# A change to a kernel

A Trainium2 kernel in Tile for eight cores. Each change is traced through the code before it is run; then its result is given, and at the end why.

## The inputs

From the reference program:

~~~python
kernel_name = 'mk_flamingo_gated_d1_seqx_r4_825e32'
~~~

The reference program's inputs, by name, type and shape, before any split over the cores:

~~~text
x: bfloat16 [4, 512, 512]
ctx_1024: bfloat16 [4, 512, 256]
g_xattn: bfloat16 [1]
g_ffn: bfloat16 [1]
L0_xattn_Wq: bfloat16 [128, 256]
L0_xattn_bq: bfloat16 [128]
L0_xattn_Wk: bfloat16 [128, 256]
L0_xattn_bk: bfloat16 [128]
L0_ffn_W_up: bfloat16 [2048, 512]
L0_ffn_W_gate: bfloat16 [2048, 512]
L0_ffn_W_down: bfloat16 [512, 2048]
~~~

## The kernel

This version passes the check below.

~~~python
import ml_dtypes
import numpy as np
import concourse.bass as bass
import concourse.tile as tile
from concourse import mybir
from concourse.libnrt import PhysicalAddress, get_dma_mask_from_physical, logical_to_physical_core_id
F32 = mybir.dt.float32
BF16 = mybir.dt.bfloat16
U16 = mybir.dt.uint16
ALU = mybir.AluOpType
ACT = mybir.ActivationFunctionType
AX = mybir.AxisListType
ET = mybir.EngineType
G8 = [list(range(8))]
NW = 2048 * 512
def input_shard_spec():
    b = ("core_a", "core_b")
    e = ("core_a", "core_b", "hbm")
    return {
        "x": (b, "hbm", None),
        "ctx_1024": (b, None, None),
        "L0_ffn_W_up": (e, None),
        "L0_ffn_W_gate": (e, None),
        "L0_ffn_W_down": (None, e),
    }
def kernel(tc, ins, outs):
    with (
        tc.sbuf_pool(name="sb", bufs=1) as sb,
        tc.psum_pool(name="ps", bufs=1) as pp,
        tc.manual_schedule(engines={ET.PE, ET.Activation, ET.DVE, ET.Pool, ET.SP}),
    ):
        _body(tc, ins, outs, sb, pp)
def _body(tc, ins, outs, sb, pp):
    nc = tc.nc
    V, S, PE = nc.vector, nc.scalar, nc.tensor
    out = outs[0][:, :, :].flatten_outer_dims()
    x_in = ins["x"][:, :, :].flatten_outer_dims()
    ctx_in = ins["ctx_1024"][:, :, :].flatten_outer_dims()
    def T(shape, dt, name):
        return sb.tile(shape, dt, name=name)
    def PB(k, shape, dt=F32):
        return pp.tile(shape, dt, name=f"bank{k}", tag=f"bank{k}")
    zw = T([128, 128], BF16, "zw")
    V.memset(zw[:], 0.0)
    ident = T([128, 128], BF16, "ident")
    V.memset(ident[:], 1.0)
    nc.gpsimd.affine_select(out=ident[:], in_=ident[:], compare_op=ALU.is_equal, fill=0.0, base=0, pattern=[[-1, 128]], channel_multiplier=1)
    wraw = T([128, 3, 1024], BF16, "wraw")
    xs = T([128, 2, 512], BF16, "xs")
    cs = T([128, 4, 256], BF16, "cs")
    wqk = T([128, 2, 256], BF16, "wqk")
    bqk = T([128, 2], BF16, "bqk")
    gg = T([128, 2], BF16, "gg")
    for k in range(2):
        nc.sync.dma_start(out=cs[:, 2 * k:2 * k + 2], in_=ctx_in[k * 256:(k + 1) * 256].rearrange("(t p) c -> p t c", p=128))
    nc.sync.dma_start(out=wqk[:, 1], in_=ins["L0_xattn_Wk"][:, :])
    nc.sync.dma_start(out=wqk[:, 0], in_=ins["L0_xattn_Wq"][:, :])
    nc.sync.dma_start(out=xs[:], in_=x_in.rearrange("(t p) d -> p t d", p=128))
    nc.sync.dma_start(out=wraw[:, 0].rearrange("p (j d) -> p j d", j=2), in_=ins["L0_ffn_W_up"][:, :].rearrange("(j p) d -> p j d", p=128))
    nc.gpsimd.dma_start(out=bqk[:, 1:2], in_=ins["L0_xattn_bk"][:].unsqueeze(1))
    nc.gpsimd.dma_start(out=gg[:, 0:1], in_=ins["g_xattn"][:].unsqueeze(0).to_broadcast([128, 1]))
    nc.gpsimd.dma_start(out=bqk[:, 0:1], in_=ins["L0_xattn_bq"][:].unsqueeze(1))
    nc.gpsimd.dma_start(out=gg[:, 1:2], in_=ins["g_ffn"][:].unsqueeze(0).to_broadcast([128, 1]))
    nc.sync.dma_start(out=wraw[:, 1].rearrange("p (j d) -> p j d", j=2), in_=ins["L0_ffn_W_gate"][:, :].rearrange("(j p) d -> p j d", p=128))
    nc.sync.dma_start(out=wraw[:, 2].rearrange("p (t e) -> p t e", t=4), in_=ins["L0_ffn_W_down"][:, :].rearrange("(t p) e -> p t e", p=128))
    S.preload_act_table_set("natural_log_exp_and_others")
    stat_all = T([128, 9, 2, 2], BF16, "stat_all")
    stat_d = T([128, 9, 2], BF16, "stat_d")
    w_all = [[T([128, 8, 4, 128], BF16, f"w_all{m}{j}") if m + j else None for j in range(2)] for m in range(2)]
    w_first = [T([128, 8, 256], BF16, f"w_first{c}") for c in range(2)]
    wd_all = [T([128, 8, 512], BF16, f"wd_all{j}") for j in range(2)]
    o_all = [T([128, 8, n], BF16, f"o_all{k}") for k, n in enumerate((256, 256, 256, 256))]
    with tc.collective(
        replica_groups=G8,
        shared_outs=[stat_all[:, 0:8], stat_d[:, 0:8], w_first[0][:], w_first[1][:]] + [w_all[m][j][:] for m in range(2) for j in range(2) if m + j] + [t[:] for t in wd_all] + [t[:] for t in o_all],
        sems=13,
    ) as cc:
        def bcast(k, dst, src, pat="R p f -> S p R f"):
            n = cc.remote_dma_broadcast_einops(dst, src, remote_sem=cc.sems[k], repeat=pat)
            cc.wait_inc(cc.sems[k], n, acquire=[dst])
        onesb = T([128, 128], BF16, "onesb")
        V.memset(onesb[:], 1.0)
        invd = T([128, 128], BF16, "invd")
        V.memset(invd[:], 1.0 / 512)
        unit = T([128, 128], BF16, "unit")
        V.memset(unit[:], 1.0 / NW)
        eps_hi = 1e-8 * NW / 128
        eps_hi, eps_lo = float(np.float32(eps_hi).astype(ml_dtypes.bfloat16)), eps_hi - float(np.float32(eps_hi).astype(ml_dtypes.bfloat16))
        V.memset(stat_all[:, 8, 0], eps_hi)
        V.memset(stat_all[:, 8, 1], eps_lo)
        V.memset(stat_d[:, 8, 0:1], eps_hi)
        V.memset(stat_d[:, 8, 1:2], eps_lo)
        two = T([128, 2], BF16, "two")
        V.memset(two[:, 0:1], 2.0)
        V.memset(two[:, 1:2], -1.0)
        pst = T([128, 2], F32, "pst")
        pair = T([128, 2, 2], BF16, "pair")
        pair_d = T([128, 2], BF16, "pair_d")
        c192 = T([128, 1], F32, "c192")
        V.memset(c192[:], 192.0)
        eps = T([128, 1], F32, "eps")
        V.memset(eps[:], 1e-5)
        wmp = PB(1, [128, 128])
        def warm(n, o=wmp[:]):
            for _ in range(n):
                PE.matmul(o, zw[:], zw[:], start=True, stop=True)
        warm(19)
        cT = T([128, 2, 512], BF16, "cT")
        pc = [PB(3, [128, 512], BF16), PB(4, [128, 512], BF16)]
        for t in range(4):
            for c in range(2):
                PE.transpose(pc[c][:, t * 128:(t + 1) * 128], cs[:, t, c * 128:(c + 1) * 128], ident[:])
        wqkT = T([128, 2, 2, 128], BF16, "wqkT")
        pw = [PB(2, [128, 2, 128], BF16), PB(7, [128, 2, 128], BF16)]
        for m in (1, 0):
            for c in range(2):
                PE.transpose(pw[m][:, c], wqk[:, m, c * 128:(c + 1) * 128], ident[:])
        pxt = PB(0, [128, 4, 256], BF16)
        def xtrans(j, src, dst):
            for t in range(2):
                PE.transpose(dst[:, j, t * 128:(t + 1) * 128], src[:, t, j * 128:(j + 1) * 128], ident[:])
        S.copy(cT[:, 0], pc[0][:])
        V.tensor_copy(cT[:, 1], pc[1][:])
        S.copy(wqkT[:, 1], pw[1][:])
        V.tensor_copy(wqkT[:, 0], pw[0][:])
        bqf = T([128, 2], F32, "bqf")
        xT = T([128, 4, 256], BF16, "xT")
        xhT = T([128, 4, 258], BF16, "xhT")
        nc.gpsimd.memset(xhT[:, :, 256:258], 1.0)
        tg = T([128, 2], F32, "tg")
        def tanh_exp(k):
            S.activation(out=tg[:, k:k + 1], in_=gg[:, k:k + 1], func=ACT.Exp, scale=2.0)
        def tanh_steps(k):
            g = tg[:, k:k + 1]
            V.tensor_scalar(out=g, in0=g, scalar1=1.0, scalar2=None, op0=ALU.add)
            yield
            V.reciprocal(g, g)
            yield
            V.tensor_scalar(out=g, in0=g, scalar1=-2.0, scalar2=1.0, op0=ALU.mult, op1=ALU.add)
            yield
        tanh_exp(0)
        tanh0 = tanh_steps(0)
        warm(6)
        B = [5, 6, 3, 4]
        Bt = [1, 5, 6, 3]
        qkT = T([128, 2, 512], BF16, "qkT")
        pq = [[PB(B[2 - 2 * m + n], [128, 256]) for n in range(2)] for m in range(2)]
        for m in (1, 0):
            for n in range(2):
                for c in range(2):
                    PE.matmul(pq[m][n][:], wqkT[:, m, c], cT[:, c, n * 256:(n + 1) * 256], start=(c == 0), stop=(c == 1))
        for j in range(4):
            xtrans(j, xs, pxt)
        st6 = T([128, 2, 6], F32, "st6")
        mv = T([128, 2, 2], F32, "mv")
        R1 = T([128, 2], F32, "R1")
        xh = T([128, 2, 512], BF16, "xh")
        wabs = T([128, 3, 1024], U16, "wabs")
        wTp = [None] * 3
        def w_abs(m, lo):
            V.tensor_scalar(out=wabs[:, m, lo:], in0=wraw[:, m, lo:].bitcast(U16), scalar1=0x7FFF, scalar2=None, op0=ALU.bitwise_and)
        def w_transpose(m, bank, js=(0, 1)):
            if 0 in js:
                wTp[m] = PB(bank, [128, 1024], BF16)
            for j in js:
                for t in range(4):
                    if m < 2:
                        src = wraw[:, m].rearrange("p (j d) -> p j d", j=2)[:, j, t * 128:(t + 1) * 128]
                    else:
                        src = wraw[:, 2].rearrange("p (t e) -> p t e", t=4)[:, t, j * 128:(j + 1) * 128]
                    PE.transpose(wTp[m][:, (j * 4 + t) * 128:(j * 4 + t + 1) * 128], src, ident[:])
        misc = PB(7, [128, 512])
        def w_sum(m):
            ops = []
            for k in range(8):
                a = wabs[:, m, k * 128:(k + 1) * 128].bitcast(BF16)
                if m == 0 and k < 4:
                    ops += [(wraw[:, m, k * 128:(k + 1) * 128], two[:, 1:2]), (a, two[:, 0:1])]
                else:
                    ops.append((a, onesb[:, 0:1]))
            for k, (a, b) in enumerate(ops):
                PE.matmul(misc[:, m:m + 1], a, b, start=(k == 0), stop=(k == len(ops) - 1))
        def qk_evac(m, n, eng):
            o, b = qkT[:, m, n * 256:(n + 1) * 256], bqf[:, m:m + 1]
            if eng is V:
                V.tensor_scalar(out=o, in0=pq[m][n][:], scalar1=b, scalar2=None, op0=ALU.add)
            else:
                S.activation(out=o, in_=pq[m][n][:], func=ACT.Identity, bias=b)
        for m in (1, 0):
            nc.gpsimd.tensor_copy(bqf[:, m:m + 1], bqk[:, m:m + 1])
        nc.gpsimd.tensor_scalar(out=wabs[:, 0, 0:512].bitcast(BF16), in0=wraw[:, 0, 0:512], scalar1=0.0, scalar2=None, op0=ALU.max)
        w_transpose(0, 2)
        V.bn_stats(out=st6[:, 0], in_=xs[:, 0])
        next(tanh0)
        V.bn_stats(out=st6[:, 1], in_=xs[:, 1])
        next(tanh0)
        qk_evac(1, 0, S)
        qk_evac(1, 1, V)
        qk_evac(0, 0, S)
        for t in range(2):
            V.bn_aggr(out=mv[:, t], in_=st6[:, t])
        next(tanh0)
        S.activation(out=R1[:], in_=mv[:, :, 1], func=ACT.Ln, bias=eps[:])
        S.activation(out=R1[:], in_=R1[:], func=ACT.Exp, scale=-0.5)
        qk_evac(0, 1, S)
        S.copy(xT[:], pxt[:])
        w_abs(0, 512)
        w_abs(1, 0)
        pe = [None] * 4
        pt = [None] * 4
        pS = [None] * 4
        PT = T([128, 4, 4, 128], BF16, "PT")
        nmx = T([128, 4], BF16, "nmx")
        w = T([128, 4], F32, "w")
        y = T([128, 4, 256], BF16, "y")
        def energy(i):
            pe[i] = PB(B[i], [128, 512])
            PE.matmul(pe[i][:], qkT[:, 0, i * 128:(i + 1) * 128], qkT[:, 1], start=True, stop=True)
        def rowmax(i):
            with nc.allow_low_precision("the shift of a softmax"):
                V.tensor_reduce(out=nmx[:, i:i + 1], in_=pe[i][:], axis=AX.X, op=ALU.max, negate=True)
        def energy_t(i):
            pt[i] = PB(Bt[i], [128, 4, 128])
            for j in range(4):
                PE.matmul(pt[i][:, j], qkT[:, 1, j * 128:(j + 1) * 128], qkT[:, 0, i * 128:(i + 1) * 128], start=(j == 0), stop=False)
        def shift(i):
            PE.matmul(pt[i][:], nmx[:, i:i + 1].to_broadcast([128, 128]), ident[:].unsqueeze(1).to_broadcast([128, 4, 128]), start=False, stop=True)
        def expo(i):
            S.activation(out=PT[:, i].rearrange("p a b -> p (a b)"), in_=pt[i][:].rearrange("p a b -> p (a b)"), func=ACT.Exp)
        def xmix(i):
            pS[i] = PB(Bt[i], [128, 258])
            for j in range(4):
                PE.matmul(pS[i][:, 0:257], PT[:, i, j], xhT[:, j, 0:257], start=(j == 0), stop=(j == 3))
        def recip(i):
            V.reciprocal(w[:, i:i + 1], pS[i][:, 256:257])
        def mixed(i):
            V.scalar_tensor_tensor(out=y[:, i], in0=pS[i][:, 0:256], scalar=w[:, i:i + 1], in1=xT[:, i], op0=ALU.mult, op1=ALU.add)
        scl = T([128, 4], F32, "scl")
        inv = T([128, 4], F32, "inv")
        qa = [T([128, 512], BF16, f"qa{k}") for k in range(6)]
        qw = [T([128, 512], BF16, f"qw{k}") for k in range(6)]
        def q_round(m, j, eng, lo=0, hi=512):
            k = m * 2 + j
            src = wTp[m][:, j * 512 + lo:j * 512 + hi]
            if eng is V:
                V.tensor_scalar(out=qa[k][:, lo:hi], in0=src, scalar1=inv[:, m:m + 1], scalar2=192.0, op0=ALU.mult, op1=ALU.add)
            else:
                S.activation(out=qa[k][:, lo:hi], in_=src, func=ACT.Identity, scale=inv[:, m:m + 1], bias=c192[:])
        def q_clip(m, j, lo=0, hi=512):
            k = m * 2 + j
            V.tensor_scalar(out=qa[k][:, lo:hi], in0=qa[k][:, lo:hi], scalar1=193.0, scalar2=191.0, op0=ALU.min, op1=ALU.max)
        def q_send(m, j, lo=0, hi=512):
            k = m * 2 + j
            V.tensor_scalar(out=qw[k][:, lo:hi], in0=qa[k][:, lo:hi], scalar1=192.0, scalar2=None, op0=ALU.subtract)
            if k == 0:
                c = lo // 256
                bcast(2 + 10 * c, w_first[c][:], qw[k][:, lo:hi])
            else:
                dst = wd_all[j][:] if m == 2 else w_all[m][j][:].rearrange("p r t e -> p r (t e)")
                bcast(2 + k, dst, qw[k][:])
        pxh = PB(0, [128, 4, 256], BF16)
        def split(hi, lo, src):
            with nc.allow_low_precision("the two halves of one number"):
                V.tensor_copy(hi, src)
                yield
                V.tensor_tensor(out=lo, in0=src, in1=hi, op=ALU.subtract)
                yield
        energy(0)
        energy(1)
        energy_t(0)
        w_sum(1)
        w_sum(0)
        rowmax(0)
        def norm_rows(t, eng):
            eng.tensor_scalar(out=xh[:, t], in0=xs[:, t], scalar1=mv[:, t, 0:1], scalar2=R1[:, t:t + 1], op0=ALU.subtract, op1=ALU.mult)
        norm_rows(0, V)
        norm_rows(1, nc.gpsimd)
        hi_lo = split(pair[:, 0], pair[:, 1], misc[:, 0:2])
        next(hi_lo)
        shift(0)
        expo(0)
        energy(2)
        for t in range(2):
            for j in range(4):
                PE.transpose(pxh[:, j, t * 128:(t + 1) * 128], xh[:, t, j * 128:(j + 1) * 128], ident[:])
            if t == 0:
                energy(3)
        S.activation(out=xhT[:, :, 0:256], in_=pxh[:], func=ACT.Identity, scale=tg[:, 0:1])
        energy_t(1)
        rowmax(1)
        next(hi_lo)
        bcast(0, stat_all[:, 0:8], pair[:], "R p h f -> S p R h f")
        shift(1)
        expo(1)
        energy_t(2)
        PE.matmul(misc[:, 8:44], unit[:], stat_all[:].rearrange("p r h f -> p (r h f)"), start=True, stop=True)
        rowmax(2)
        shift(2)
        expo(2)
        energy_t(3)
        rowmax(3)
        V.tensor_reduce(out=scl[:, 0:2], in_=misc[:, 8:44].rearrange("p (a f) -> p f a", f=2), axis=AX.X, op=ALU.add)
        V.reciprocal(inv[:, 0:2], scl[:, 0:2])
        shift(3)
        expo(3)
        for c in range(2):
            q_round(0, 0, V, c * 256, c * 256 + 256)
        xmix(0)
        for c in range(2):
            q_clip(0, 0, c * 256, c * 256 + 256)
        for c in range(2):
            q_send(0, 0, c * 256, c * 256 + 256)
            if c == 0:
                recip(0)
        xmix(1)
        def wd_abs(h):
            S.activation(out=wabs[:, 2, h * 512:h * 512 + 512].bitcast(BF16), in_=wraw[:, 2, h * 512:h * 512 + 512], func=ACT.Abs, accum_out=pst[:, h:h + 1])
        wd_abs(0)
        mixed(0)
        recip(1)
        s1 = T([128, 256], BF16, "s1")
        S.activation(out=s1[:], in_=pS[1][:, 0:256], func=ACT.Copy, scale=w[:, 1:2])
        nc.gpsimd.tensor_tensor(out=y[:, 1], in0=s1[:], in1=xT[:, 1], op=ALU.add)
        xmix(2)
        pS3 = [PB(4, [128, 128]), PB(Bt[3], [128, 130])]
        for c in (1, 0):
            n = 128 + c
            for j in range(4):
                PE.matmul(pS3[c][:, 0:n], PT[:, 3, j], xhT[:, j, c * 128:c * 128 + n], start=(j == 0), stop=(j == 3))
        recip(2)
        w_transpose(1, 0, (0,))
        q_round(1, 0, S)
        mixed(2)
        pM = misc[:, 256:512]
        for n, i in enumerate((0, 2, 1)):
            PE.matmul(pM, invd[:], y[:, i], start=(n == 0), stop=False)
        V.reciprocal(w[:, 3:4], pS3[1][:, 128:129])
        for c in (1, 0):
            o = slice(c * 128, c * 128 + 128)
            V.scalar_tensor_tensor(out=y[:, 3, o], in0=pS3[c][:, 0:128], scalar=w[:, 3:4], in1=xT[:, 3, o], op0=ALU.mult, op1=ALU.add)
        PE.matmul(pM, invd[:], y[:, 3], start=False, stop=True)
        ph = PB(Bt[3], [128, 2, 512], BF16)
        for i in range(4):
            for t in range(2):
                PE.transpose(ph[:, t, i * 128:(i + 1) * 128], y[:, i, t * 128:(t + 1) * 128], ident[:])
        hT = T([128, 4, 256], BF16, "hT")
        sq = T([128, 4, 256], BF16, "sq")
        x2 = T([128, 2, 512], BF16, "x2")
        w_transpose(1, 0, (1,))
        q_clip(1, 0)
        def center(i):
            V.tensor_tensor(out=hT[:, i], in0=y[:, i], in1=pM, op=ALU.subtract)
            S.activation(out=sq[:, i], in_=hT[:, i], func=ACT.Square)
        center(0)
        q_send(1, 0)
        for i in range(1, 4):
            center(i)
        wd_abs(1)
        q_round(0, 1, V)
        q_clip(0, 1)
        V.tensor_tensor(out=sq[:, 0:2], in0=sq[:, 0:2], in1=sq[:, 2:4], op=ALU.add)
        q_send(0, 1)
        V.tensor_tensor(out=pst[:, 0:1], in0=pst[:, 0:1], in1=pst[:, 1:2], op=ALU.add)
        for _ in split(pair_d[:, 0:1], pair_d[:, 1:2], pst[:, 0:1]):
            pass
        bcast(1, stat_d[:, 0:8], pair_d[:])
        q_round(1, 1, V)
        q_clip(1, 1)
        q_send(1, 1)
        tanh_exp(1)
        for t in range(2):
            S.copy(x2[:, t], ph[:, t])
        def wtile(m, j, r, t):
            if m + j:
                return w_all[m][j][:, r, t]
            return w_first[t // 2][:, r, (t % 2) * 128:(t % 2 + 1) * 128]
        def proj(m, j, r2, bank):
            b = PB(bank, [128, 2, 256])
            for u in range(2):
                for t in range(4):
                    PE.matmul(b[:, u], wtile(m, j, r2 * 2 + u, t), hT[:, t], start=(t == 0), stop=(t == 3))
            return b
        ups = [PB(Bt[r2], [128, 2, 256]) for r2 in range(3)]
        def up0(r2, ts):
            for t in ts:
                for u in range(2):
                    PE.matmul(ups[r2][:, u], wtile(0, 0, r2 * 2 + u, t), hT[:, t], start=(t + u == 0), stop=(t == 3 and u == 1))
        for ts in ((0,), (1,), (2, 3)):
            for r2 in range(3):
                up0(r2, ts)
            if ts == (0,):
                w_transpose(2, 4)
        pv = PB(7, [128, 512])
        for j in range(2):
            PE.matmul(pv[:, 0:256], invd[:], sq[:, j], start=(j == 0), stop=(j == 1))
        ups.append(proj(0, 0, 3, Bt[3]))
        xx = T([128, 2, 128], F32, "xx")
        R = T([128, 256], F32, "R")
        Rl = T([128, 2], F32, "Rl")
        S.activation(out=R[:], in_=pv[:, 0:256], func=ACT.Ln, bias=eps[:])
        S.activation(out=R[:], in_=R[:], func=ACT.Exp, scale=-0.5)
        S.preload_act_table_set("silu_and_others")
        hid = T([128, 2, 8, 256], BF16, "hid")
        def flat(a):
            return a.rearrange("p a b -> p (a b)")
        def upscale(pu):
            su = sb.tile([128, 2, 256], F32, name="su", tag="su", bufs=3)
            V.tensor_tensor(out=su[:], in0=pu[:], in1=R[:].unsqueeze(1).to_broadcast([128, 2, 256]), op=ALU.mult)
            sl = sb.tile([128, 512], F32, name="sl", tag="sl", bufs=4)
            S.activation(out=sl[:], in_=flat(su[:]), func=ACT.Silu, scale=scl[:, 0:1])
            return sl
        def gated(j, r2, sl, pg):
            V.tensor_tensor(out=flat(hid[:, j, r2 * 2:r2 * 2 + 2]), in0=sl[:], in1=flat(pg[:]), op=ALU.mult)
        sls = [upscale(u) for u in ups[:3]]
        gs = [proj(1, 0, 0, 2)]
        PE.matmul(pv[:, 272:290], unit[:], stat_d[:].rearrange("p r h -> p (r h)"), start=True, stop=True)
        gated(0, 0, sls[0], gs[0])
        for t in range(2):
            V.tensor_tensor_reduce(out=xx[:, t], in0=R[:, t * 128:(t + 1) * 128], in1=ident[:], scale=1.0, scalar=0.0, op0=ALU.mult, op1=ALU.add, accum_out=Rl[:, t:t + 1])
        V.tensor_reduce(out=scl[:, 2:3], in_=pv[:, 272:290].unsqueeze(1), axis=AX.X, op=ALU.add)
        sls.append(upscale(ups[3]))
        V.reciprocal(inv[:, 2:3], scl[:, 2:3])
        gs.append(proj(1, 0, 1, 0))
        gated(0, 1, sls[1], gs[1])
        q_round(2, 0, V)
        gs.append(proj(1, 0, 2, 1))
        q_clip(2, 0)
        gated(0, 2, sls[2], gs[2])
        q_send(2, 0)
        gs.append(proj(1, 0, 3, 5))
        pu = [proj(0, 1, 0, 6)]
        q_round(2, 1, V)
        gated(0, 3, sls[3], gs[3])
        q_clip(2, 1)
        sl = [upscale(pu[0])]
        q_send(2, 1)
        pu.append(proj(0, 1, 1, 3))
        for _ in tanh_steps(1):
            pass
        cf = T([128, 2], F32, "cf")
        V.tensor_scalar(out=cf[:], in0=Rl[:], scalar1=scl[:, 1:2], scalar2=scl[:, 2:3], op0=ALU.mult, op1=ALU.mult)
        V.tensor_scalar(out=cf[:], in0=cf[:], scalar1=tg[:, 1:2], scalar2=None, op0=ALU.mult)
        sl.append(upscale(pu[1]))
        pg = [proj(1, 1, 0, 2)]
        gated(1, 0, sl[0], pg[0])
        pg.append(proj(1, 1, 1, 0))
        gated(1, 1, sl[1], pg[1])
        for r2, a in ((2, 1), (3, 5)):
            pu.append(proj(0, 1, r2, a))
            sl.append(upscale(pu[r2]))
        for r2, a in ((2, 4), (3, 6)):
            pg.append(proj(1, 1, r2, a))
            gated(1, r2, sl[r2], pg[r2])
        om = T([128, 2, 512], BF16, "om")
        pieces = [(0, 0, 256), (0, 256, 512), (1, 0, 256), (1, 256, 512)]
        for k, (t, lo, hi) in enumerate(pieces):
            po = PB([3, 2, 0, 1][k], [128, hi - lo])
            for j in range(2):
                for r in range(8):
                    PE.matmul(po[:], hid[:, j, r, t * 128:(t + 1) * 128], wd_all[j][:, r, lo:hi], start=(j == 0 and r == 0), stop=(j == 1 and r == 7))
            V.scalar_tensor_tensor(out=om[:, t, lo:hi], in0=po[:], scalar=cf[:, t:t + 1], in1=x2[:, t, lo:hi], op0=ALU.mult, op1=ALU.add)
        outv = out.rearrange("(r t p) d -> t p r d", r=8, t=2)
        for arm in tc.SwitchCoreId([ET.Pool, ET.SP], n=256):
            rank = arm.logical % 8
            phys = [logical_to_physical_core_id(arm.logical - rank + r, arm.node_id_4, trn_type="TRN2") for r in range(8)]
            dst = PhysicalAddress.from_phys(phys[0])
            mask = [get_dma_mask_from_physical(p, phys[0]) for p in phys]
            total = sum(bin(m).count("1") for m in mask[1:])
            for k, (t, lo, hi) in enumerate(pieces):
                if rank:
                    cc.remote_dma(
                        o_all[k][:, rank],
                        om[:, t, lo:hi],
                        remote_sem=cc.sems[8 + k],
                        pid=dst.pnc,
                        routing_id=dst.rid,
                        dma_engine_mask=mask[rank],
                    )
                else:
                    nc.sync.dma_start(out=outv[t][:, 0, lo:hi], in_=om[:, t, lo:hi])
                    cc.wait_inc(cc.sems[8 + k], total, acquire=[o_all[k][:]])
                    nc.sync.dma_start(out=outv[t][:, 1:8, lo:hi], in_=o_all[k][:, 1:8])
~~~

## The check

Each version is built for the chip and then run in the instruction-level simulator with its race detector on. The run must end, and the outputs must be finite and agree with the reference within bounds. A version can fail by a data race, a semaphore race, a deadlock, NaN or inf, wrong values, a read of memory that it has not written, or a refusal by the build. The simulator fills memory that was never written with NaN and refuses most reads of bytes that still belong to an earlier tile. Tile gives a tile its slot at its first write; tiles of one tag take their slots in the order in which the code first writes them, while other ready work may be reordered; a deadlock over slots is found when the kernel is built. The race detector takes semaphore waits and drains, with what follows from them, as order. Queue order serves between TensorE's matmuls and transposes, except in the row-tile case below; on another engine it does not order a compute instruction's write after an earlier compute instruction's read, whatever the distance. It also counts as data races, when nothing orders them, two engines on one PSUM bank and 32-partition quadrant, reads included; two matmuls from different row tiles of one tiling mode into one bank and quadrant; and two Pool instructions in which different Q7 cores both read or both write the same 16 partitions, the cores being counted from each operand's start partition. A wait on an engine's compute instruction covers its earlier compute instructions. Most reads of SBUF or PSUM bytes last written under another tensor's name are refused, padding included.

## Change 1, to the kernel above

~~~diff
--- before.py
+++ after.py
@@ -274,22 +274,21 @@
         def norm_rows(t, eng):
             eng.tensor_scalar(out=xh[:, t], in0=xs[:, t], scalar1=mv[:, t, 0:1], scalar2=R1[:, t:t + 1], op0=ALU.subtract, op1=ALU.mult)
         norm_rows(0, V)
-        norm_rows(1, nc.gpsimd)
         hi_lo = split(pair[:, 0], pair[:, 1], misc[:, 0:2])
         next(hi_lo)
+        norm_rows(1, V)
+        next(hi_lo)
+        bcast(0, stat_all[:, 0:8], pair[:], "R p h f -> S p R h f")
         shift(0)
         expo(0)
         energy(2)
+        energy(3)
         for t in range(2):
             for j in range(4):
                 PE.transpose(pxh[:, j, t * 128:(t + 1) * 128], xh[:, t, j * 128:(j + 1) * 128], ident[:])
-            if t == 0:
-                energy(3)
         S.activation(out=xhT[:, :, 0:256], in_=pxh[:], func=ACT.Identity, scale=tg[:, 0:1])
         energy_t(1)
         rowmax(1)
-        next(hi_lo)
-        bcast(0, stat_all[:, 0:8], pair[:], "R p h f -> S p R h f")
         shift(1)
         expo(1)
         energy_t(2)
@@ -346,7 +345,6 @@
         hT = T([128, 4, 256], BF16, "hT")
         sq = T([128, 4, 256], BF16, "sq")
         x2 = T([128, 2, 512], BF16, "x2")
-        w_transpose(1, 0, (1,))
         q_clip(1, 0)
         def center(i):
             V.tensor_tensor(out=hT[:, i], in0=y[:, i], in1=pM, op=ALU.subtract)
@@ -364,9 +362,6 @@
         for _ in split(pair_d[:, 0:1], pair_d[:, 1:2], pst[:, 0:1]):
             pass
         bcast(1, stat_d[:, 0:8], pair_d[:])
-        q_round(1, 1, V)
-        q_clip(1, 1)
-        q_send(1, 1)
         tanh_exp(1)
         for t in range(2):
             S.copy(x2[:, t], ph[:, t])
@@ -389,7 +384,11 @@
             for r2 in range(3):
                 up0(r2, ts)
             if ts == (0,):
+                w_transpose(1, 0, (1,))
                 w_transpose(2, 4)
+        q_round(1, 1, V)
+        q_clip(1, 1)
+        q_send(1, 1)
         pv = PB(7, [128, 512])
         for j in range(2):
             PE.matmul(pv[:, 0:256], invd[:], sq[:, j], start=(j == 0), stop=(j == 1))
~~~

### Trace

1. The diff, hunk by hunk.
 - Hunk 1: row 1 of `xh` moves from Pool to VectorE. The second `next(hi_lo)` and `bcast(0, ...)` (`pair`, `stat_all`, `cc.sems[0]`) move ahead of `shift(0)`. `energy(3)` (bank 4) moves ahead of the `xh` transposes into `pxh` (bank 0).
 - Hunk 2: `w_transpose(1, 0, (1,))` leaves its place before `q_clip(1, 0)`. It writes `wTp[1]` columns 512:1024, bank 0.
 - Hunk 3: `q_round(1, 1, V)`, `q_clip(1, 1)`, `q_send(1, 1)` leave (`qa[3]`, `qw[3]`, `w_all[1][1]`, `cc.sems[5]`).
 - Hunk 4: the transposes return after `up0(..., (0,))`, before `w_transpose(2, 4)`; the round, clip and send return after the `ts` loops, before `pv`.

2. `norm_rows(1, V)`: `xs` is bf16 in SBUF, `mv[:, 1, 0:1]` and `R1[:, 1:2]` are both F32 [128,1] scalars of one dtype, and every operand starts at partition 0. `mv` comes from `bn_aggr` and `R1` from the two ScalarE activations, both written before. The operands are legal and the bytes are written under their names. Rows 0 and 1 of `xh` are disjoint, and PE reads them through tile dependencies.

3. Is the low half computed from the right high half? First trip of `split`: `V.tensor_copy(hi, src)`, then a yield. Second trip: `tensor_tensor(out=lo, in0=src, in1=hi)`, then a yield. Two `next` calls remain, both before `bcast(0, ...)`, so both halves of `pair` are written. The Trainium skill's VectorE page says the pipeline drain does not make a same-engine read-after-write safe; `hi` is a tracked tile, so its dependency receives a semaphore. Only `misc` is in PSUM, within the limit of one PSUM tensor input.

4. Does bank 7 collide now that the subtract is earlier? Both `w_sum` calls are written before it, and the next PE write there is `PE.matmul(misc[:, 8:44], ...)`, after it in code. These share the tile `misc`, so accesses by two engines are serialized. That matmul's `start=True` clears bits of a bank whose sums are complete.

5. `energy(3)`: `pe[3] = PB(B[3], ...)` is bank 4. Its previous holders are `pc[1]`, then `pq[0][1]`, read by `qk_evac(0, 1, S)`. `qkT` already needs that evacuation. `energy(2)` takes bank 3 from `pq[0][0]`. Neither needs anything emitted later, and `energy_t(1)` in bank 5 still follows `rowmax(0)`. `energy_t(3)` (bank 3) is written after `rowmax(2)`, and `pS3[0]` (bank 4) after `rowmax(3)`. First-write order within each bank tag is unchanged.

6. Could the queues block? PE reaches `shift(0)` needing `rowmax(0)`, already ahead on VectorE. The transposes for t=1 need `norm_rows(1, V)`, which depends on nothing from them. `rowmax(1)` needs `energy(1)`, emitted early. No cycle arises.

7. Does a later bank-0 tile overtake the moved transposes? Bank 0 goes `pxt`, `pxh`, `wTp[1]`, then `proj(1, 0, 1, 0)`. That last one comes after `q_round(1, 1, V)`. Between, `ups[0..2]` hold banks 1, 5 and 6, `wTp[2]` bank 4, `ph` and then `ups[3]` bank 3, `pv` bank 7, and `proj(1, 0, 0, 2)` bank 2. `wTp[1]` therefore keeps its slot until its last reader.

8. Do transposes inside the open `ups` groups spoil them? Clearing is confined to the bank written, here 0 and 4. The groups have their one `start` at t=0,u=0 and stay in 1, 5, 6. In `wTp[1]` itself the second transposes touch columns 512:1024; clearing bits leaves the data of the first half, which ScalarE's `q_round(1, 0, S)` reads under dependency anyway. Each output is 128 contiguous bf16, even and aligned, so pairs land properly.

9. Communication order: broadcasts run on semaphores 0, 2, 12, 4, 3, 1, 5, 6, 7 before and after, one each; remote outputs use 8 to 11. Removing and re-adding `q_send(1, 1)` carries its `wait_inc` with it, since both sit in `bcast`.

10. Does the late send starve a reader? `up0` at t=0 waits only on `w_first[0]`, sent earlier by all cores; VectorE's third-hunk work then needs only those PE transposes. The first reader of `w_all[1][1]` is `proj(1, 1, 0, 2)`, long after. `inv[:, 1:2]` was written with `inv[:, 0:2]`. Arithmetic is the same, so values hold; VectorE merely reaches the rounding later.

11. Weighing: no fault was found. The riskiest new access is the VectorE read of `wTp[1][:, 512:1024]` after the moved transposes; `wTp[1]` staying live until `proj(1, 0, 1, 0)` closes it. The engine that executes `wait_inc` is not printed, though the unchanged send order makes it harmless. A pass is forecast.

Verdict before the run: it passes the check (chance of passing: 89 in 100).

### Result

The version passed the check.

## Why change 1 passed

A near version read memory that it had not written, or went out of bounds:

~~~text
concourse.bass_interp.WorkerFailure: Worker process crashed during simulation: 1 (exit code 1), 2 (exit code 1), 3 (exit code 1), 4 (exit code 1), 5 (exit code 1), 6 (exit code 1), 7 (exit code 1), 8 (exit code 1)
Worker 1 raised RuntimeError: Attempt to read data for psum tensor bank0_412 (id: 27) accessed memory that's potentially conflicting with
- bank0_290 (line 42, id: 13)
(The other workers' errors are in this exception's `raised`, and on stderr.)
~~~

From that version to this one:

~~~diff
--- before.py
+++ after.py
@@ -363,7 +363,4 @@
             pass
         bcast(1, stat_d[:, 0:8], pair_d[:])
-        q_round(1, 1, V)
-        q_clip(1, 1)
-        q_send(1, 1)
         tanh_exp(1)
         for t in range(2):
@@ -390,4 +387,7 @@
                 w_transpose(1, 0, (1,))
                 w_transpose(2, 4)
+        q_round(1, 1, V)
+        q_clip(1, 1)
+        q_send(1, 1)
         pv = PB(7, [128, 512])
         for j in range(2):
~~~

The place most easily broken is the split of `w_transpose(1, 0, ...)`. Its second half, `js=(1,)`, writes columns 512:1024 of `wTp[1]`, which `q_round(1, 1, V)` reads. The change moves that writer down into the `if ts == (0,):` branch, so the reader must move below it. It does: `q_round(1, 1, V)`, `q_clip(1, 1)` and `q_send(1, 1)` now stand after the `ts` loops.

The near version had moved the transposes but left the three calls after `bcast(1, ...)`. VectorE then read the half of `wTp[1]` that no transpose had yet written. The message fits: `bank0_412` was read while its bytes still conflicted with `bank0_290`. Likely these are `wTp[1]` and the earlier bank-0 tile `pxh`; the message gives no kernel names for them. Only the first half, `js=(0,)`, had been written under the new tile.

The deciding rule comes from the stated check and the message: most reads of bytes that still belong to an earlier tile are refused, and this VectorE read was. The code supplies the order, since a read written before its writer has no dependency on it.

The move also stays ahead of `proj(1, 0, 1, 0)`, the next bank-0 tile, and of `proj(1, 1, 0, 2)`, the first reader of `w_all[1][1]`.

On a chip. No chip run of this version is shown, and a pass in the simulator leaves that open.

The trace in hindsight. The forecast was right. Step 11 decided it by naming the read of `wTp[1][:, 512:1024]` "after the moved transposes". It credited slot lifetime for the safety, while the near run shows that the position of `q_round(1, 1, V)` is what matters; step 10 has that dependency.

Step 10 is false in "`up0` at t=0 waits only on `w_first[0]`": those matmuls also read `hT[:, 0]`, written by `center(0)`. The conclusion stands.

Step 11 left open which engine executes `wait_inc`. By default none does: it declares a count, and later accesses to the acquired buffer wait for it. The semaphore order in step 9 recounts as 0, 2, 12, 4, 3, 1, 5, 6, 7, and the banks in steps 5 and 7 recount correctly.

To carry over. When a PE transpose that fills part of a PSUM tile is moved later, check that every reader of that part moves below it, and still precedes the next tile of the same bank.
